# Expert feed-forward pipeline: cross-engine waits and Vector instruction order inside the slots

A Trainium2 kernel in raw Bass, reviewed for correctness before it was run.

## The reference

~~~python
import numpy as np
import jax
import jax.numpy as jnp
def _softmax(x, axis=-1):
    return jax.nn.softmax(x, axis=axis)
def _gelu(x):
    return jax.nn.gelu(x, approximate=True)
def _silu(x):
    return jax.nn.silu(x)
def _sigmoid(x):
    return jax.nn.sigmoid(x)
def _layernorm(x, axis=-1, eps=1e-05):
    m = jnp.mean(x, axis=axis, keepdims=True)
    v = jnp.var(x, axis=axis, keepdims=True)
    return (x - m) / jnp.sqrt(v + eps)
def _scatter_add(tgt, idx, src, axis=0):
    return tgt.at[idx].add(src)
def _segment_sum(src, seg, n):
    return jax.ops.segment_sum(src, seg, n)
kernel_name = 'mk_sandwich_d1_jaxref_r8_e0248d'
def setup_inputs(seed: int=0):
    np.random.seed(seed)
    _w = jnp.asarray
    def _L0_attn_setup():
        import jax, jax.numpy as jnp
        import numpy as np
        B, T, C = (4, 512, 128)
        key = jax.random.key(seed)
        ks = jax.random.split(key, 6)
        s = 1.0 / np.sqrt(C)
        x = jax.random.normal(ks[0], (B, T, C), dtype=jnp.float32)
        Wi = jax.random.uniform(ks[1], (C, C), jnp.float32, -s, s)
        bi = jax.random.uniform(ks[2], (C,), jnp.float32, -s, s)
        Wr = jax.random.uniform(ks[3], (C, C), jnp.float32, -s, s)
        br = jax.random.uniform(ks[4], (C,), jnp.float32, -s, s)
        cap_lambda = jax.random.uniform(ks[5], (1,), jnp.float32, 0.9, 0.999)
        return {'x': x, 'Wi': Wi, 'bi': bi, 'Wr': Wr, 'br': br, 'cap_lambda': cap_lambda}
    _L0_attn_in = _L0_attn_setup()
    def _L0_ffn_setup():
        import jax, jax.numpy as jnp
        import numpy as np
        E = 32
        K = 4
        H = 128
        I = 96
        ROUTED_SCALING_FACTOR = 1.0
        key = jax.random.key(seed)
        k0, k1, k2, k3, k4, k5 = jax.random.split(key, 6)
        return {'hidden_states': jax.random.normal(k0, (1, 256, H), jnp.float32), 'gate_w': jax.random.normal(k1, (E, H), jnp.float32) * 0.02, 'w1': jax.random.normal(k2, (E, H, I), jnp.float32) * 0.02, 'w3': jax.random.normal(k3, (E, H, I), jnp.float32) * 0.02, 'w2': jax.random.normal(k4, (E, I, H), jnp.float32) * 0.02, 'e_bias': jax.random.normal(k5, (E,), jnp.float32) * 0.02}
    _L0_ffn_in = _L0_ffn_setup()
    _d = {'L0_attn_x': _L0_attn_in['x'], 'L0_attn_Wi': _L0_attn_in['Wi'], 'L0_attn_bi': _L0_attn_in['bi'], 'L0_attn_Wr': _L0_attn_in['Wr'], 'L0_attn_br': _L0_attn_in['br'], 'L0_attn_cap_lambda': _L0_attn_in['cap_lambda'], 'L0_ffn_gate_w': _L0_ffn_in['gate_w'], 'L0_ffn_w1': _L0_ffn_in['w1'], 'L0_ffn_w3': _L0_ffn_in['w3'], 'L0_ffn_w2': _L0_ffn_in['w2'], 'L0_ffn_e_bias': _L0_ffn_in['e_bias']}
    _x0 = _d['L0_attn_x']
    _d['L0_attn_x'] = jax.random.normal(jax.random.fold_in(jax.random.key(seed), 1), (16, 256, 128), dtype=_x0.dtype)
    del _x0
    return _d
def reference(L0_attn_x, L0_attn_Wi, L0_attn_bi, L0_attn_Wr, L0_attn_br, L0_attn_cap_lambda, L0_ffn_gate_w, L0_ffn_w1, L0_ffn_w3, L0_ffn_w2, L0_ffn_e_bias):
    def _L0_attn_ref(x, Wi, bi, Wr, br, cap_lambda):
        import jax, jax.numpy as jnp
        import numpy as np
        B, T, C = (4, 512, 128)
        it = jax.nn.sigmoid(jnp.einsum('btc,dc->btd', x, Wi) + bi)
        rt = jax.nn.sigmoid(jnp.einsum('btc,dc->btd', x, Wr) + br)
        at = jnp.exp(-8.0 * jax.nn.softplus(cap_lambda) * rt)
        gx = jnp.sqrt(1.0 - at ** 2) * (it * x)
        def step(h, inp):
            a, g = inp
            h = a * h + g
            return (h, h)
        _, ys = jax.lax.scan(step, jnp.zeros((x.shape[0], x.shape[2]), x.dtype), (jnp.swapaxes(at, 0, 1), jnp.swapaxes(gx, 0, 1)))
        return jnp.swapaxes(ys, 0, 1)
    def _L0_ffn_ref(hidden_states, gate_w, w1, w3, w2, e_bias):
        import jax, jax.numpy as jnp
        import numpy as np
        E = 32
        K = 4
        H = 128
        I = 96
        ROUTED_SCALING_FACTOR = 1.0
        orig_shape = hidden_states.shape
        x = hidden_states.reshape(-1, orig_shape[-1])
        T = x.shape[0]
        router_logits = x @ gate_w.T
        scores = jax.nn.sigmoid(router_logits.astype(jnp.float32))
        _, topk_ids = jax.lax.top_k(scores + e_bias[None, :], K)
        topk_w = jnp.take_along_axis(scores, topk_ids, axis=1)
        topk_w = topk_w / jnp.sum(topk_w, axis=1, keepdims=True)
        combine = jnp.zeros((T, E), jnp.float32).at[jnp.arange(T)[:, None], topk_ids].add(topk_w)
        g = jnp.einsum('th,ehi->tei', x, w1)
        u = jnp.einsum('th,ehi->tei', x, w3)
        a = jax.nn.silu(g) * u * combine[:, :, None].astype(x.dtype)
        out = jnp.einsum('tei,eih->th', a, w2)
        out = out * ROUTED_SCALING_FACTOR
        return out.reshape(orig_shape)
    x = L0_attn_x
    x = x + _layernorm(_L0_attn_ref(_layernorm(x, axis=-1), L0_attn_Wi, L0_attn_bi, L0_attn_Wr, L0_attn_br, L0_attn_cap_lambda), axis=-1)
    x = x + _layernorm(_L0_ffn_ref(_layernorm(x, axis=-1), L0_ffn_gate_w, L0_ffn_w1, L0_ffn_w3, L0_ffn_w2, L0_ffn_e_bias), axis=-1)
    return x
_drawn_inputs = setup_inputs
def setup_inputs(seed=0):
    import zlib
    import numpy as np
    out = dict(_drawn_inputs(seed))
    spreads = {}
    factors = {'L0_attn_br': 4.451}
    for name, (base, spread) in spreads.items():
        noise = np.random.default_rng([zlib.crc32(name.encode()), seed]).standard_normal(out[name].shape)
        drawn = base * np.exp(spread * noise) if base else spread * noise
        out[name] = jnp.asarray(drawn.astype(out[name].dtype))
    for name, factor in factors.items():
        out[name] = (out[name] * factor).astype(out[name].dtype)
    return out
~~~

## The kernel before

This version passed the check below.

Parts that the change does not touch are left out, as marked.

~~~python
from contextlib import ExitStack
import concourse.bass as bass
from concourse import mybir
ALU = mybir.AluOpType
ACT = mybir.ActivationFunctionType
AX_X, AX_XY = mybir.AxisListType.X, mybir.AxisListType.XY
F32 = mybir.dt.float32
BF16 = mybir.dt.bfloat16
F16 = mybir.dt.float16
U32 = mybir.dt.uint32
I32 = mybir.dt.int32
P = 128
EPS = 1e-5
K = 4
GT = 4
HALVES = 2
SLOTS = 4
DVE_TABLES = 17
def sandwich_kernel(nc: bass.Bass, x, Wi, bi, Wr, br, cap, gate_w, w1, w3, w2, e_bias, out, xs, ys):
    B, T, C = x.shape
    E, _, I = w1.shape
    TILES = B * T // P
    G = TILES // GT
    GH = G // HALVES
    TH = TILES // HALVES
    GC = GT * P
    SEQ = T
    REGION = TH * P + P
    MAX_BLOCKS = ys[0].shape[0] // P
# ... lines 30 to 32 left out
    with ExitStack() as ctx:
        def sb(name, shape, dt=F32):
            return ctx.enter_context(nc.sbuf_tensor(name, shape, dt))
        def sem(name):
            return ctx.enter_context(nc.semaphore(name))
        bank = [ctx.enter_context(nc.psum_tensor(f"bank{i}", [P, 512], F32)) for i in range(8)]
# ... lines 39 to 90 left out
        xbT_h, xbT_l = sb("xbT_h", [C, 2, 2, P], F16), sb("xbT_l", [C, 2, 2, P], F16)
        act_t, silu2, act_a = (sb(n, [P, 2, 2, I]) for n in ("act_t", "silu2", "act_a"))
        act_h, act_l = sb("act_h", [P, 2, 2, I], F16), sb("act_l", [P, 2, 2, I], F16)
        aT, yb = sb("aT", [I, 2, 2, 2, P], F16), sb("yb", [P, 2, 2, C])
# ... lines 95 to 124 left out
        s_ys = [[sem(f"s_ys{h}_{p}") for p in range(2)] for h in range(HALVES)]
        b_xT, b_xh, b_xl, b_gu, b_tanh, b_silu, b_act, b_ah, b_al, b_aT, b_aTc, b_y, b_yc = (
            [sem(f"{n}{h}") for h in range(HALVES)] for n in (
                "b_xT", "b_xh", "b_xl", "b_gu", "b_tanh", "b_silu", "b_act", "b_ah", "b_al", "b_aT", "b_aTc", "b_y", "b_yc"))
        v_wmax, pe_wmax, v_wrow, pe_wrow, v_wscale, a_wh, v_wl = (sem(n) for n in (
            "v_wmax", "pe_wmax", "v_wrow", "pe_wrow", "v_wscale", "a_wh", "v_wl"))
# ... lines 131 to 256 left out
        def _(act):
# ... lines 258 to 304 left out
                act.activation(stdh[:], mvh[:, :, 1], ACT.Sqrt, bias=eps_c[:]).then_inc(a_stdh, 1)
            def std_second(g):
                act.wait_ge(v_var2, g + 1)
                act.activation(std2[:], mv2[:, :, 1], ACT.Sqrt, bias=eps_c[:]).then_inc(a_std2, 1)
            def norm_mixed(g):
                act.wait_ge(v_shifth, g + 1)
                ge(act, v_x1, g)
                norm(hn, lambda j: ps_h[:, j * P:(j + 1) * P], rstdh, shifth).then_inc(a_hn, 1)
            def norm_second(g):
                act.wait_ge(v_shift2, g + 1)
                ge(act, pe_x2T, g)
                ge(act, a_x2c, g)
                norm(xn2, lambda j: x_sb[:, bass.ds(g * GT + j, 1), :].rearrange("p a c -> p (a c)"),
                     rstd2, shift2).then_inc(a_xn2, 1)
            def copy_second(g):
                act.wait_ge(pe_x2T, g + 1)
                ge(act, pe_logit, g)
                act.copy(xn2T[:], ps_x2T[:]).then_inc(a_x2T, 1)
            def keep_second(g):
                act.wait_ge(a_xn2, g + 1)
                act.copy(xn2_all[:, bass.ds(g * GT, GT), :], xn2[:]).then_inc(a_x2c, 1)
            def scores(g):
                act.wait_ge(pe_logit, g + 1)
                ge(act, v_chosen, g)
                act.activation(th[:].rearrange("p j e -> p (j e)"), ps_logit[:, 0:GT * E], ACT.Tanh,
                               scale=0.5).then_inc(a_th, 1)
            def step(s, mix, nxt, old, sec, rt):
                if mix:
                    gates(s)
                if rt:
                    scores(s - 3)
                if mix:
                    retained(s)
                if nxt:
                    std_first(s + 1)
                if mix:
                    root(s)
                if old:
                    std_mixed(s - 1)
                if sec:
                    std_second(s - 2)
                if nxt:
                    norm_first(s + 1)
                if old:
                    norm_mixed(s - 1)
                if sec:
                    norm_second(s - 2)
                if nxt:
                    copy_first(s + 1)
                if sec:
                    copy_second(s - 2)
                    keep_second(s - 2)
            std_first(0)
            norm_first(0)
            copy_first(0)
            for s in range(4):
                step(s, True, True, s >= 1, s >= 2, s >= 3)
            with act.Fori(4, G - 1) as s:
                step(s, True, True, True, True, True)
            act.wait_ge(v_wscale, 1)
            for s in range(G - 1, G + 3):
                e = slice((s - G + 1) * E // 4, (s - G + 2) * E // 4)
                act.activation(w13_h[:, e, :, :], w13_raw[:, e, :, :], ACT.Identity, scale=wscale[:, 0:1])
                act.activation(w2_h[:, e, :], w2_raw[:, e, :], ACT.Identity, scale=wscale[0:I, 1:2]).then_inc(a_wh, 1)
                step(s, s < G, False, s <= G, s <= G + 1, True)
            for h in range(HALVES):
                most = steps_value(act, h)
                act.preload_act_table(ACT.Tanh)
                def slot(t, p, on):
                    o = 1 - p
                    if on[4]:
                        act.wait_ge(b_aT[h], t - 3)
                        if on[6]:
                            act.wait_ge(b_y[h], t - 5)
                        act.copy(aT[:, p, :, :, :].rearrange("i b f t -> i (b f t)"),
                                 ps_aT[p][0:I, :].bitcast(F16)[:, 0:4 * P]).then_inc(b_aTc[h], 1)
                    if on[0]:
                        act.wait_ge(b_xT[h], t + 1)
                        act.copy(xbT_h[:, p, :, :].rearrange("c b t -> c (b t)"), ps_xbT[p][:, 0:2 * P]).then_inc(b_xh[h], 1)
                    if on[5]:
                        act.wait_ge(b_yc[h], t - 4)
                        act.dma_start(ys[h][bass.ds((t - 5) * (2 * P), 2 * P), :].rearrange("(b p) c -> p b c", p=P),
                                      yb[:, o, :, :]).then_inc(s_ys[h][o], 16)
                    if on[1]:
                        act.wait_ge(b_gu[h], t)
                        act.activation(act_t[:, o, :, :], ps_gu[o][:, 0:4 * I].rearrange(
                            "t (b w i) -> t b w i", b=2, w=2)[:, :, 0, :], ACT.Tanh, scale=wscale[:, 2:3]).then_inc(b_tanh[h], 1)
                for t in range(6):
                    if h and t == 4:
                        wait_apart(act, b_y[h - 1], most_before * 2 + 6)
                    slot(t, t % 2, stages(t))
                most_before = most
                with act.Fori(1, most + 1) as q:
                    for p in range(2):
                        slot(q * 2 + 4 + p, p, stages())
                for t in range(5):
                    slot(most * 2 + 6 + t, t % 2, stages(left=t))
            for g in range(G):
                act.wait_ge(c_ve, g + 1)
                act.activation(std3[:, g % 2, :], mv3[:, g % 2, :, 1], ACT.Sqrt, bias=eps_c[:]).then_inc(c_std, 1)
        @block.vector
        def _(dve):
            def bn(source, st):
                for j in range(GT):
                    ins = dve.bn_stats(st[:, j, :], source(j))
                return ins
            def aggregate(st, mv):
                for j in range(GT):
                    ins = dve.bn_aggr(mv[:, j, :], st[:, j, :])
                return ins
            def x_tile(g):
                return lambda j: x_sb[:, bass.ds(g * GT + j, 1), :].rearrange("p a c -> p (a c)")
            def stats_first(g):
                wait_apart(dve, s_x, 16 * (g + 1))
                bn(x_tile(g), st1).then_inc(v_st1, 1)
            def var_first(g):
                wait_apart(dve, v_st1, g + 1)
                ge(dve, v_shift1, g)
                aggregate(st1, mv1).then_inc(v_var1, 1)
            def rstd(g, a_std, r, std, v_rstd):
                dve.wait_ge(a_std, g + 1)
                dve.reciprocal(r[:], std[:]).then_inc(v_rstd, 1)
            def shift(g, v_rstd, r, mv, out, v_shift):
                dve.wait_ge(v_rstd, g + 1)
                dve.scalar_tensor_tensor(out=out[:], in0=mv[:, :, 0], scalar=-1.0, in1=r[:],
                                         op0=ALU.mult, op1=ALU.mult).then_inc(v_shift, 1)
            def recur(g):
                dve.wait_ge(a_gate, g + 1)
                dve.scalar_tensor_tensor(out=gated[:], in0=ti[:], scalar=1.0, in1=xnT[:],
                                         op0=ALU.add, op1=ALU.mult).then_inc(v_gated, 1)
                dve.wait_ge(v_gated, g + 1)
                dve.tensor_tensor(gx[:], bq[:], gated[:], ALU.mult).then_inc(v_gx, 1)
            def scan(g):
                dve.wait_ge(v_gx, g + 1)
                ge(dve, pe_h, g)
                for t in range(0, GC, SEQ):
                    ins = dve.tensor_tensor_scan(hT[:, t:t + SEQ], at[:, t:t + SEQ], gx[:, t:t + SEQ], 0.0,
                                                 ALU.mult, ALU.add)
                ins.then_inc(v_scan, 1)
            def add_mixed(g):
                dve.wait_ge(a_hn, g + 1)
                dve.tensor_tensor(x_sb[:, bass.ds(g * GT, GT), :], x_sb[:, bass.ds(g * GT, GT), :], hn[:],
                                  ALU.add).then_inc(v_x1, 1)
            def choose(g):
                dve.wait_ge(a_th, g + 1)
                dve.scalar_tensor_tensor(out=biased[:], in0=th[:], scalar=0.5,
                                         in1=ebias_half[:].unsqueeze(1).to_broadcast([P, GT, E]),
                                         op0=ALU.mult, op1=ALU.add).then_inc(v_biased, 1)
            def best(g):
                wait_apart(dve, v_biased, g + 1)
# ... lines 455 to 473 left out
            def weights_chosen(g):
                dve.tensor_tensor(chosen[:], hot_all[:, bass.ds(g * GT, GT), :, :],
                                  th[:].unsqueeze(2).to_broadcast([P, GT, K, E]), ALU.mult).then_inc(v_chosen, 1)
            def count(g, reset=0):
                dve.wait_ge(v_mask, g + 1)
# ... lines 479 to 487 left out
            def rows(g):
                dve.wait_ge(v_pos, g + 1)
                dve.tensor_tensor(picked[:], hot_all[:, bass.ds(g * GT, GT), :, :],
                                  pos[:].unsqueeze(2).to_broadcast([P, GT, K, E]), ALU.mult).then_inc(v_picked, 1)
                dve.wait_ge(v_wsel, g + 1)
                dve.tensor_scalar(wscore[:], wsel[:], 0.5, 0.5, ALU.mult, ALU.add).then_inc(v_wscore, 1)
                wait_apart(dve, v_picked, g + 1)
                group = row_f[:, bass.ds(g * GT, GT), :]
# ... lines 496 to 503 left out
            def step(s, mix, nxt, old, sec, rt, between=None, before=None):
# ... lines 505 to 549 left out
                if rt:
# ... lines 551 to 553 left out
                    dve.tensor_tensor(wt_all[:, bass.ds((s - 3) * GT, GT), :], wscore[:],
                                      winv[:].unsqueeze(2).to_broadcast([P, GT, K]), ALU.mult).then_inc(v_wt, 1)
                if mix:
                    recur(s)
                if mix:
                    scan(s)
            def tables(h):
# ... lines 561 to 572 left out
                link(dve.tensor_copy(nblk[:], nblk_i[:]))
                link(dve.tensor_tensor_scan(cum[:], ones_e[:], nblk[:], 0.0, ALU.mult, ALU.add))
                link(dve.tensor_scalar(past[:], cum[:], iota_p[:], None, ALU.is_le))
                link(dve.tensor_tensor(past_n[:], past[:], nblk[:], ALU.mult))
                link(dve.tensor_reduce(tcol[:, 0:1], past[:], AX_X, ALU.add))
                link(dve.tensor_reduce(tcol[:, 1:2], past_n[:], AX_X, ALU.add))
                link(dve.tensor_scalar(tcol[:, 2:3], tcol[:, 0:1], float(E - 1), None, ALU.min))
                link(dve.tensor_tensor(tcol[:, 3:4], iota_p[:], tcol[:, 1:2], ALU.subtract))
                link(dve.tensor_scalar(tcol[:, 4:5], tcol[:, 3:4], float(P), None, ALU.mult))
                link(dve.scalar_tensor_tensor(out=tcol[:, 5:6], in0=tcol[:, 0:1], scalar=float(REGION), in1=tcol[:, 4:5],
                                              op0=ALU.mult, op1=ALU.add))
                dve.tensor_tensor(past_n[:], cnt[:], region_e[:], ALU.add).then_inc(v_tcol, 1)
                link(dve.tensor_scalar(steps_u[:, 0:1], cum[0:1, E - 1:E], -1.0 - 2.0 * SLOTS, None, ALU.add))
# ... lines 586 to 593 left out
                dve.scalar_tensor_tensor(out=pack[h][:], in0=past[:], scalar=float(P), in1=region_e[:],
                                         op0=ALU.mult, op1=ALU.subtract).then_inc(v_shift, 1)
            def result_rows(groups):
                for g in groups:
# ... lines 598 to 602 left out
                    dve.tensor_tensor(shifts[:], hot_all[:, g * GT:(g + 1) * GT, :, :],
                                      pack[h][:].unsqueeze(1).unsqueeze(1).to_broadcast([P, GT, K, E]),
                                      ALU.mult).then_inc(l_pack, 1)
                    dve.wait_ge(l_pack, n + 1)
                    dve.tensor_reduce(shift_f[:], shifts[:], AX_X, ALU.add).then_inc(l_pack, 1)
                    dve.wait_ge(l_pack, n + 2)
                    dve.tensor_tensor(row_ys[:, g * GT * K:(g + 1) * GT * K].rearrange("p (j k) -> p j k", j=GT),
                                      row_f[:, g * GT:(g + 1) * GT, :], shift_f[:], ALU.add).then_inc(v_pack, 1)
            def weights_max(part):
                dve.wait_ge(s_wexp[part], 16)
                raw = w13_raw[:, :, part, :] if part < 2 else w2_raw
                dve.tensor_reduce(wmax[0:raw.shape[0], part:part + 1], raw, AX_XY, ALU.max,
                                  apply_absolute_value=True).then_inc(v_wmax, 1)
            def weights_scale():
                n = [0]
                def link(ins):
                    n[0] += 1
                    ins.then_inc(v_wrow, 1)
                    dve.wait_ge(v_wrow, n[0])
                dve.wait_ge(pe_wmax, 1)
                link(dve.tensor_reduce(wtop3[:], ps_setup[0:1, 0:3 * P].rearrange("a (w p) -> a w p", w=3), AX_X, ALU.max))
                link(dve.tensor_scalar(wtop[:], wtop3[:, 1:3], 2.0 ** -60, None, ALU.max))
                link(dve.tensor_tensor(wtop[:, 0:1], wtop[:, 0:1], wtop3[:, 0:1], ALU.max))
                link(dve.tensor_scalar(wpow[:].bitcast(U32), wtop[:].bitcast(U32), 0x7F800000, None, ALU.bitwise_and))
                link(dve.tensor_scalar(wrow[:, 4:6], wpow[:], 2.0, None, ALU.mult))
                link(dve.reciprocal(wrow[:, 0:2], wrow[:, 4:6]))
                link(dve.tensor_copy(wrow[:, 2:3], wpow[:, 0:1]))
                link(dve.tensor_tensor(wrow[:, 6:7], wrow[:, 4:5], wrow[:, 4:5], ALU.mult))
                link(dve.tensor_tensor(wrow[:, 3:4], wrow[:, 6:7], wpow[:, 1:2], ALU.mult))
            def weights_rest(quarter):
                dve.wait_ge(a_wh, quarter + 1)
                e = slice(quarter * E // 4, (quarter + 1) * E // 4)
                dve.scalar_tensor_tensor(out=w13_l[:, e, :, :], in0=w13_raw[:, e, :, :], scalar=wscale[:, 0:1],
                                         in1=w13_h[:, e, :, :], op0=ALU.mult, op1=ALU.subtract)
                dve.scalar_tensor_tensor(out=w2_l[:, e, :], in0=w2_raw[:, e, :], scalar=wscale[0:I, 1:2],
                                         in1=w2_h[:, e, :], op0=ALU.mult, op1=ALU.subtract).then_inc(v_wl, 1)
            stats_first(0)
            var_first(0)
            dve.wait_ge(s_small, 64)
            dve.memset(decay[:, 4:5], 0.25)
            dve.wait_ge(s_decay, 1)
            dve.scalar_tensor_tensor(out=decay[:, 5:6], in0=decay[:, 0:1], scalar=0.0, in1=decay[:, 3:4],
                                     op0=ALU.max, op1=ALU.add).then_inc(l_tab, 1)
            dve.wait_ge(l_tab, 1)
            dve.tensor_scalar(decay[:, 5:6], decay[:, 5:6], -4.0, None, ALU.mult).then_inc(s_decay, 1)
            dve.wait_ge(s_setT, 1)
            dve.tensor_copy(wiT[:], ps_setup[:, 0:P])
            dve.tensor_copy(wrT[:], ps_setup[:, P:2 * P])
            dve.tensor_copy(gateT[:], ps_setup[:, 2 * P:2 * P + E]).then_inc(s_wT, 1)
            dve.wait_ge(s_const, 2)
            dve.tensor_copy(ident_h[:], ident[:]).then_inc(s_wT, 1)
            dve.tensor_scalar(ebias_half[:], ebias[:], 0.5, None, ALU.add).then_inc(v_ebias, 1)
            dve.wait_ge(v_ebias, 1)
            rstd(0, a_std1, rstd1, std1, v_rstd1)
            shift(0, v_rstd1, rstd1, mv1, shift1, v_shift1)
            for s in range(4):
                step(s, True, True, s >= 1, s >= 2, s >= 3,
                     between=[None, lambda: weights_max(0), lambda: (weights_max(1), weights_max(2)), weights_scale][s])
            with dve.Fori(4, GH + 3) as s:
                step(s, True, True, True, True, True)
            dve.wait_ge(pe_wrow, 1)
            dve.tensor_copy(wscale[:, 0:4], ps_setup[:, 0:4]).then_inc(v_wscale, 1)
            for s in range(GH + 3, G + 3):
                step(s, s < G, s + 1 < G, s <= G, s <= G + 1, True, between=lambda: weights_rest(s - G + 1),
                     before=[lambda: tables(0), None, lambda: result_rows((0, 1)), lambda: result_rows((2, 3))][s - G + 1])
            tables(1)
            for h in range(HALVES):
                most = steps_value(dve, h)
                if h:
                    result_rows(range(GH, G))
                def slot(t, q, p, on):
                    gu = ps_gu[p][:, 0:4 * I].rearrange("t (b w i) -> t b w i", b=2, w=2)
                    if on[2]:
                        dve.wait_ge(b_tanh[h], t - 1)
                        dve.scalar_tensor_tensor(out=silu2[:, p, :, :], in0=act_t[:, p, :, :], scalar=1.0,
                                                 in1=gu[:, :, 0, :], op0=ALU.add, op1=ALU.mult).then_inc(b_silu[h], 1)
                    if on[0]:
                        dve.wait_ge(b_xh[h], t + 1)
                        dve.tensor_tensor(xbT_l[:, p, :, :].rearrange("c b t -> c (b t)"), ps_xbT[p][:, 0:2 * P],
                                          xbT_h[:, p, :, :].rearrange("c b t -> c (b t)"), ALU.subtract).then_inc(b_xl[h], 1)
                    if on[2]:
                        dve.wait_ge(b_silu[h], t - 1)
                        if on[4]:
                            dve.wait_ge(b_al[h], t - 3)
                        dve.tensor_tensor(act_a[:, p, :, :], silu2[:, p, :, :], gu[:, :, 1, :], ALU.mult).then_inc(b_act[h], 1)
                    if on[2]:
                        dve.wait_ge(b_act[h], t - 1)
                        if on[4]:
                            dve.wait_ge(b_aT[h], t - 3)
                        dve.tensor_copy(act_h[:, p, :, :], act_a[:, p, :, :]).then_inc(b_ah[h], 1)
                        dve.wait_ge(b_ah[h], t - 1)
                        dve.tensor_tensor(act_l[:, p, :, :], act_a[:, p, :, :], act_h[:, p, :, :], ALU.subtract).then_inc(b_al[h], 1)
                    if on[4]:
                        dve.wait_ge(b_y[h], t - 3)
                        if on[6]:
                            dve.wait_ge(s_ys[h][p], q * 16)
                        dve.tensor_copy(yb[:, p, :, :].rearrange("t b c -> t (b c)"), ps_y[p][:, 0:2 * P]).then_inc(b_yc[h], 1)
                for t in range(6):
                    if h and t == 4:
                        for p in range(2):
                            wait_apart(dve, s_ys[0][p], most_before * 16 + 48)
                    slot(t, t // 2 - 2, t % 2, stages(t))
                most_before = most
                with dve.Fori(1, most + 1) as q:
                    for p in range(2):
                        slot(q * 2 + 4 + p, q, p, stages())
                for t in range(4):
                    slot(most * 2 + 6 + t, most + 1 + t // 2, t % 2, stages(left=t))
            def combine(g, h):
                b = g % 2
                n = [g * (K + 1)]
                def link(ins):
                    n[0] += 1
                    ins.then_inc(l_mix, 1)
                    wait_apart(dve, l_mix, n[0])
                if g >= 2:
                    dve.wait_ge(c_fin, g - 1)
                if g < G - 1:
                    dve.wait_ge(s_yk[g], 16 * GT * K)
                for k in range(K):
                    if g == G - 1:
                        dve.wait_ge(s_last[k], 16 * GT)
                    for j in range(GT):
                        t = g * GT + j
                        y = yk[h][:, t - h * TH, k, :]
                        if k == 0:
                            ins = dve.tensor_scalar(mix[:, b, j, :], y, wt_all[:, t, 0:1], None, ALU.mult)
                        else:
                            ins = dve.scalar_tensor_tensor(out=mix[:, b, j, :], in0=y, scalar=wt_all[:, t, k:k + 1],
                                                           in1=mix[:, b, j, :], op0=ALU.mult, op1=ALU.add)
                    link(ins)
                link(bn(lambda j: mix[:, b, j, :], st3))
                aggregate(st3, mv3[:, b, :, :]).then_inc(c_ve, 1)
                assert n[0] == (g + 1) * (K + 1)
            def finish(g):
                b = g % 2
                dve.wait_ge(c_std, g + 1)
                dve.reciprocal(rstd3[:, b, :], std3[:, b, :]).then_inc(c_rstd, 1)
                dve.wait_ge(c_rstd, g + 1)
                for j in range(GT):
                    dve.tensor_scalar(mix[:, b, j, :], mix[:, b, j, :], mv3[:, b, j, 0:1], rstd3[:, b, j:j + 1],
                                      ALU.subtract, ALU.mult).then_inc(s_fin, 1)
                dve.wait_ge(s_fin, GT * (g + 1))
                dve.tensor_tensor(x_sb[:, g * GT:(g + 1) * GT, :], mix[:, b, :, :], x_sb[:, g * GT:(g + 1) * GT, :],
                                  ALU.add).then_inc(c_fin, 1)
            dve.tensor_scalar(wt_all[:], wt_all[:], wscale[:, 3:4], None, ALU.mult).then_inc(v_wt, 1)
            dve.wait_ge(v_wt, G + 1)
            for g in range(G):
                combine(g, g // GH)
                if g:
                    finish(g - 1)
            finish(G - 1)
        @block.tensor
        def _(pe):
            pe.wait_ge(s_const, 2)
            pe.wait_ge(s_wmix, 48)
            pe.transpose(ps_setup[:, 0:P], wi_raw[:], ident[:])
            pe.transpose(ps_setup[:, P:2 * P], wr_raw[:], ident[:])
            pe.transpose(ps_setup[:, 2 * P:2 * P + E], gate_raw[:], ident[0:E, 0:E]).then_inc(s_setT, 1)
            def turn_first(g):
                pe.wait_ge(a_xn, g + 1)
# ... lines 764 to 778 left out
                pe.wait_ge(a_xn2, g + 1)
                ge(pe, a_x2T, g)
                for j in range(GT):
                    ins = pe.transpose(ps_x2T[:, j * P:(j + 1) * P], xn2[:, j, :], ident[:])
                ins.then_inc(pe_x2T, 1)
            def router(g):
                pe.wait_ge(a_x2T, g + 1)
                ge(pe, a_th, g)
                for j in range(GT):
                    ins = pe.matmul(ps_logit[:, j * E:(j + 1) * E], xn2T[:, j * P:(j + 1) * P], gateT[:],
                                    start=True, stop=True)
                ins.then_inc(pe_logit, 1)
            def positions(g, reset):
                pe.wait_ge(v_mask, g + 1)
                ge(pe, v_seen, g + reset)
                for j in range(GT):
                    dst = ps_pos[:, j * E:(j + 1) * E]
                    pe.matmul(dst, ones[:], seen[:], start=True, stop=False)
                    for i in range(j):
                        pe.matmul(dst, ones[:], mask[:, i, :], start=False, stop=False)
                    ins = pe.matmul(dst, before[:], mask[:, j, :], start=False, stop=True)
                ins.then_inc(pe_pos, 1)
            def tables(h):
                pe.wait_ge(v_seen, (h + 1) * GH + h)
                pe.matmul(ps_pos[:, 128:128 + E], ones[:], seen[:], start=True, stop=True).then_inc(pe_cnt, 1)
                pe.wait_ge(v_tcol, h + 1)
                pe.transpose(ps_setup[0:1, 0:P], tcol[:, 2:3], ident[:])
                pe.transpose(ps_setup[0:1, P:2 * P], tcol[:, 5:6], ident[:]).then_inc(pe_tab, 1)
            def step(s, mix, nxt, sec, rt, reset=0):
                if rt:
                    positions(s - 3, reset)
                if nxt:
                    turn_first(s + 1)
                if sec:
                    turn_second(s - 2)
                if mix:
                    mixed(s)
                if nxt:
                    mixer(s + 1)
                if sec:
                    router(s - 2)
            turn_first(0)
            pe.wait_ge(s_wT, 2)
            mixer(0)
            for s in range(4):
                step(s, True, True, s >= 2, s >= 3)
                if s == 2:
                    pe.wait_ge(v_wmax, 3)
                    for part in range(3):
                        ins = pe.transpose(ps_setup[0:1, part * P:(part + 1) * P], wmax[:, part:part + 1], ident[:])
                    ins.then_inc(pe_wmax, 1)
            pe.wait_ge(v_wrow, 9)
            pe.matmul(ps_setup[:, 0:4], ones_row[:], wrow[:, 0:4], start=True, stop=True).then_inc(pe_wrow, 1)
            with pe.Fori(4, GH + 3) as s:
                step(s, True, True, True, True)
            tables(0)
            for s in range(GH + 3, G + 3):
                step(s, s < G, s + 1 < G, s < G + 2, True, 1)
            tables(1)
            pe.wait_ge(v_wl, 4)
            experts = rows_loader(pe, "expert", 10, (0, 1, 2, 3, 6, 7, 8, 9))
            for h in range(HALVES):
                most = steps_value(pe, h)
                def slot(t, q, p, on, e_gu, e_y):
                    o = 1 - p
                    if on[0]:
                        for b in range(2):
                            pe.wait_ge(s_xb[h][2 * p + b], q * 16 + 48)
                            ins = pe.transpose(ps_xbT[p][:, b * P:(b + 1) * P], xb[:, 2 * p + b, :], ident[:])
                        ins.then_inc(b_xT[h], 1)
                    if on[1]:
                        pe.wait_ge(b_xl[h], t)
                        if on[3]:
                            pe.wait_ge(b_act[h], t - 2)
                        for b in range(2):
                            dst = ps_gu[o][:, b * 2 * I:(b + 1) * 2 * I]
                            w_h, w_l = (w13[:, bass.ds(e_gu[b], 1), f, :, :].rearrange("c a w i -> c (a w i)") for f in range(2))
                            pe.matmul(dst, xbT_h[:, o, b, :], w_h, start=True, stop=False)
                            pe.matmul(dst, xbT_h[:, o, b, :], w_l, start=False, stop=False)
                            ins = pe.matmul(dst, xbT_l[:, o, b, :], w_h, start=False, stop=True)
                        ins.then_inc(b_gu[h], 1)
                    if on[4]:
                        pe.wait_ge(b_aTc[h], t - 3)
                        if on[6]:
                            pe.wait_ge(b_yc[h], t - 5)
                        for b in range(2):
                            dst = ps_y[p][:, b * P:(b + 1) * P]
                            w_h, w_l = (w2s[:, bass.ds(e_y[b], 1), f, :].rearrange("i a c -> i (a c)") for f in range(2))
                            pe.matmul(dst, aT[:, p, b, 0, :], w_h, start=True, stop=False)
                            pe.matmul(dst, aT[:, p, b, 0, :], w_l, start=False, stop=False)
                            ins = pe.matmul(dst, aT[:, p, b, 1, :], w_h, start=False, stop=True)
                        ins.then_inc(b_y[h], 1)
                    if on[3]:
                        pe.wait_ge(b_al[h], t - 2)
                        aT16 = ps_aT[o][0:I, :].bitcast(F16)
                        for b in range(2):
                            for f, part in enumerate((act_h, act_l)):
                                at16 = (2 * b + f) * P
                                ins = pe.transpose(aT16[:, at16:at16 + P], part[:, o, b, :], ident_h[:])
                        ins.then_inc(b_aT[h], 1)
                def step(t, q, on0, on1):
                    if isinstance(q, int) and q == -2:
                        e = [None] * 6 + experts(expert_of[h], 0, E - 1)[0:2]
                    elif isinstance(q, int) and q == -1:
                        e = [None] * 4 + experts(expert_of[h], 2, E - 1)[0:4]
                    else:
                        e = experts(expert_of[h], q * SLOTS, E - 1)
                    e_y, e_gu = e[0:4], e[4:8]
                    slot(t, q, 0, on0, e_gu[0:2], e_y[0:2])
                    slot(t + 1, q, 1, on1, e_gu[2:4], e_y[2:4])
                for t in (0, 2, 4):
                    if h and t == 4:
                        wait_apart(pe, b_yc[h - 1], most_before * 2 + 6)
                    step(t, t // 2 - 2, stages(t), stages(t + 1))
                most_before = most
                with pe.Fori(1, most + 1) as q:
                    step(q * 2 + 4, q, stages(), stages())
                for t in (0, 2):
                    step(most * 2 + 6 + t, most + 1 + t // 2, stages(left=t), stages(left=t + 1))
_INS = ["L0_attn_x", "L0_attn_Wi", "L0_attn_bi", "L0_attn_Wr", "L0_attn_br", "L0_attn_cap_lambda",
        "L0_ffn_gate_w", "L0_ffn_w1", "L0_ffn_w3", "L0_ffn_w2", "L0_ffn_e_bias"]
def kernel(**inputs):
    import numpy as _np
    import concourse.bacc as _bacc
    from concourse import mybir as _mybir
    from concourse.bass_utils import run_bass_kernel_spmd as _run
    nc = _bacc.Bacc("TRN2", target_bir_lowering=False, num_devices=1)
    arrays, args = {}, []
    for name in _INS:
        a = _np.ascontiguousarray(inputs[name])
        arrays[f"in_{name}_dram"] = a
        args.append(nc.dram_tensor(f"in_{name}_dram", a.shape, _mybir.dt.from_np(a.dtype), kind="ExternalInput").ap())
    shape = inputs["L0_attn_x"].shape
    experts = inputs["L0_ffn_gate_w"].shape[0]
    fp32 = _mybir.dt.float32
    args.append(nc.dram_tensor("out_0_dram", shape, fp32, kind="ExternalOutput").ap())
    tokens = shape[0] * shape[1] // HALVES
    blocks = -(-(tokens * K // P + experts - 1) // SLOTS) * SLOTS
    for kind, rows in (("xs", (experts + 1) * (tokens + P)), ("ys", blocks * P)):
        args.append([nc.dram_tensor(f"{kind}{h}_dram", (rows, shape[2]), fp32, kind="Internal").ap() for h in range(HALVES)])
    sandwich_kernel(nc, *args)
    r = _run(nc, [arrays], core_ids=[0])
    return r.results[0]["out_0_dram"]
~~~

## The change

The expert stage runs as a software pipeline over pairs of blocks, with Tensor, Scalar and Vector engines each working through numbered slots. The change drops four waits whose ordering is meant to follow from other waits and from each engine's program order. To make one of them follow, the gated product `act_a` moves ahead of the `xbT_l` subtraction, so that `b_xl` also vouches for the release of `ps_gu`. The aim is fewer semaphore waits per slot with the same results.

~~~diff
--- before.py
+++ after.py
@@ -373,10 +373,8 @@
                 def slot(t, p, on):
                     o = 1 - p
                     if on[4]:
                         act.wait_ge(b_aT[h], t - 3)
-                        if on[6]:
-                            act.wait_ge(b_y[h], t - 5)
                         act.copy(aT[:, p, :, :, :].rearrange("i b f t -> i (b f t)"),
                                  ps_aT[p][0:I, :].bitcast(F16)[:, 0:4 * P]).then_inc(b_aTc[h], 1)
                     if on[0]:
                         act.wait_ge(b_xT[h], t + 1)
@@ -675,21 +673,19 @@
                     if on[2]:
                         dve.wait_ge(b_tanh[h], t - 1)
                         dve.scalar_tensor_tensor(out=silu2[:, p, :, :], in0=act_t[:, p, :, :], scalar=1.0,
                                                  in1=gu[:, :, 0, :], op0=ALU.add, op1=ALU.mult).then_inc(b_silu[h], 1)
+                    if on[2]:
+                        dve.wait_ge(b_silu[h], t - 1)
+                        if on[4]:
+                            dve.wait_ge(b_al[h], t - 3)
+                        dve.tensor_tensor(act_a[:, p, :, :], silu2[:, p, :, :], gu[:, :, 1, :], ALU.mult).then_inc(b_act[h], 1)
                     if on[0]:
                         dve.wait_ge(b_xh[h], t + 1)
                         dve.tensor_tensor(xbT_l[:, p, :, :].rearrange("c b t -> c (b t)"), ps_xbT[p][:, 0:2 * P],
                                           xbT_h[:, p, :, :].rearrange("c b t -> c (b t)"), ALU.subtract).then_inc(b_xl[h], 1)
                     if on[2]:
-                        dve.wait_ge(b_silu[h], t - 1)
-                        if on[4]:
-                            dve.wait_ge(b_al[h], t - 3)
-                        dve.tensor_tensor(act_a[:, p, :, :], silu2[:, p, :, :], gu[:, :, 1, :], ALU.mult).then_inc(b_act[h], 1)
-                    if on[2]:
                         dve.wait_ge(b_act[h], t - 1)
-                        if on[4]:
-                            dve.wait_ge(b_aT[h], t - 3)
                         dve.tensor_copy(act_h[:, p, :, :], act_a[:, p, :, :]).then_inc(b_ah[h], 1)
                         dve.wait_ge(b_ah[h], t - 1)
                         dve.tensor_tensor(act_l[:, p, :, :], act_a[:, p, :, :], act_h[:, p, :, :], ALU.subtract).then_inc(b_al[h], 1)
                     if on[4]:
@@ -847,10 +843,8 @@
                             ins = pe.transpose(ps_xbT[p][:, b * P:(b + 1) * P], xb[:, 2 * p + b, :], ident[:])
                         ins.then_inc(b_xT[h], 1)
                     if on[1]:
                         pe.wait_ge(b_xl[h], t)
-                        if on[3]:
-                            pe.wait_ge(b_act[h], t - 2)
                         for b in range(2):
                             dst = ps_gu[o][:, b * 2 * I:(b + 1) * 2 * I]
                             w_h, w_l = (w13[:, bass.ds(e_gu[b], 1), f, :, :].rearrange("c a w i -> c (a w i)") for f in range(2))
                             pe.matmul(dst, xbT_h[:, o, b, :], w_h, start=True, stop=False)
@@ -858,10 +852,8 @@
                             ins = pe.matmul(dst, xbT_l[:, o, b, :], w_h, start=False, stop=True)
                         ins.then_inc(b_gu[h], 1)
                     if on[4]:
                         pe.wait_ge(b_aTc[h], t - 3)
-                        if on[6]:
-                            pe.wait_ge(b_yc[h], t - 5)
                         for b in range(2):
                             dst = ps_y[p][:, b * P:(b + 1) * P]
                             w_h, w_l = (w2s[:, bass.ds(e_y[b], 1), f, :].rearrange("i a c -> i (a c)") for f in range(2))
                             pe.matmul(dst, aT[:, p, b, 0, :], w_h, start=True, stop=False)
~~~

## The check

The check is the build for the chip, then a run in the instruction-level simulator with its race detector on. The run must end, and the outputs must be finite and agree with the reference within bounds. The ways it can end:

A. it passes
B. a data race: two accesses to the same memory (SBUF, PSUM or DRAM) that nothing orders, a PSUM bank conflict among them
C. a semaphore race: a wait that different increments can meet, or an increment or clear that is not ordered with a wait and can change what the wait sees
D. deadlock or hang: instructions wait on each other for ever, whether the build finds the cycle, the simulator stops, or the run times out
E. NaN or inf turns up in an output or on the way
F. wrong values: finite, but they differ from the reference by more than the check allows
G. a read of memory that was never written or still holds another tile's data, or an access out of bounds
H. the build refuses the kernel: no space, an operand or instruction that the hardware rules do not allow, or a check of the builder such as low-precision accumulation
I. the chip stops the program with an error

## The review, before the run

Notation: N = 2·most + 6 pairs per half. Slot t handles xT(t), gu(t-1), silu/act(t-2), aT(t-3) and y(t-4). The body of `stages` is not shown. The counts fix it: `b_y` must reach `most_before * 2 + 6`, and slots N..N+3 form the drain on PE and DVE. So `on[0]` is false in the drain, while `on[2]` stays true at slots N and N+1.

**Wait on `b_act` before the gu matmuls (removed).** gu(t-1) overwrites the `ps_gu[o]` that DVE read for pair t-3.
- PE still waits `b_xl[h] >= t`, which is xbT_l(t-1) in DVE slot t-1.
- In the new order act_a(t-3) precedes it in that same slot. The kernel already relies on a later increment covering earlier instructions of one engine, as in the `wiT`/`wrT`/`gateT` copies.
- ACT's tanh read is covered through `b_tanh`.
- The only drain slot with gu is N, and it waits on xbT_l(N-1), which exists. Safe.

**Wait on `b_y` before ACT's aT copy (removed).** `aT[:, p]` was read by y(t-6). ACT waits `b_aT[h], t - 3`, which is aT(t-4) in PE slot t-1. PE issues y(t-5) before it there and y(t-6) a slot earlier. The Trainium skill's TensorE page says matmuls finish in program order. Safe, drain included.

**Wait on `b_yc` before the y matmuls (removed).** `ps_y[p]` was read by DVE for pair t-6. PE waits `b_aTc >= t-3`, whose copy is in ACT slot t. ACT slot t-1 waited `b_yc[h], t - 5` before its output DMA. `on[5]` holds at slot 5 and throughout the drain. Safe.

**Wait on `b_aT` before `act_h` (removed).** act_h(t-2) and act_l(t-2) overwrite buffers read by PE's transposes aT(t-4), the last work of PE slot t-1.
- Steady state: DVE waits `b_xh >= t+1`. ACT slot t passes `act.wait_ge(b_aT[h], t - 3)` before producing xh(t), so the order holds through ACT.
- Drain, slot N: `on[0]` is false, so that `b_xh` wait is not executed. What DVE still knows:
  - `b_tanh >= N-1` is ACT slot N-1. It implies gu(N-2) in PE slot N-1, and ACT's own earlier wait was only `b_aT >= N-4`, pair N-5.
  - `b_y >= N-4`, from DVE slot N-1, is y(N-5) in PE slot N-1. PE issues the `on[4]` block before the `on[3]` block, so aT(N-4) comes after it.
  - `b_xh >= N`, from slot N-1, reaches only xT(N-1) on PE.
  - `b_silu`, `b_act`, `b_al` and `b_ah` are DVE's own.
  
  Nothing reaches aT(N-4). It reads `part[:, o, b, :]` of the same parity that `dve.tensor_copy(act_h[:, p, :, :], ...)` now overwrites.
- Slot N+1 repeats this. `b_tanh >= N` implies gu(N-1) and aT(N-4), and `b_y >= N-3` implies y(N-4). aT(N-3), at the end of PE slot N, is unordered against act_h(N-1) and act_l(N-1).

Timing probably hides this: four short transposes against a copy and two DVE operations. Values would then stay right, but no semaphore chain orders the write after the read. A happens-before detector should report it in the first half's drain.

**Other checks.**
- `act_a` reuse keeps `b_al >= t-3`; `silu2` to `act_a` keeps `b_silu`.
- `xbT_l[p]` reuse is covered because `b_tanh >= t-1` implies gu(t-2) finished.
- `ps_xbT[p]` is rewritten only after PE's earlier `b_xl >= t-1`.
- `ps_aT[o]` is rewritten after `b_aTc >= t-3`.
- The half transition keeps its explicit waits.
- No increment changed, so no count is short. The moved `act_a` waits on nothing that depends on xbT_l(t), so no cycle appears.
- Shapes, dtypes, initialisation and arithmetic are unchanged.

Least trust: the `act_h`/`act_l` writes in the first two drain slots.

A 17%, B 76%, C 2%, D 2%, E 0.5%, F 1.5%, G 0.5%, H 0.3%, I 0.2%.

Forecast: B.

## The result

The version failed with a data race.

~~~text
RaceCondition: Single-core race (core 0)
WRITE(act_h) without proper synchronization with prior op READ(act_h) which is PE instruction #944, but this WRITE is only synchronized with PE instructions through #943.
Prior Instruction I-4347 :  PE Matmult wait:S[b_al0]>=R[PE_tmp_4344] out=[dt.float16@bank4_set:[[1024, 96], [1, 128]]] in=[dt.float16@ident_h_set:[[128, 128], [1, 128]], dt.float16@act_h_set:[[384, 128], [1, 96]]] start_tensor_calc=True stop_tensor_calc=True is_transpose=True tile_size=(128, 128) tile_position=(0, 0) 
Current Instruction I-2953 : DVE TensorCopy wait:S[b_act0]>=R[DVE_tmp_2943] out=[dt.float16@act_h_set:[[384, 128], [1, 192]]] in=[dt.float32@act_a_set:[[384, 128], [1, 192]]]  update:S[b_ah0]++1
~~~

## The repair

A later version passed the same check. Against the failing version:

~~~diff
--- before.py
+++ after.py
@@ -679,18 +679,20 @@
                         if on[4]:
                             dve.wait_ge(b_al[h], t - 3)
                         dve.tensor_tensor(act_a[:, p, :, :], silu2[:, p, :, :], gu[:, :, 1, :], ALU.mult).then_inc(b_act[h], 1)
                     if on[0]:
                         dve.wait_ge(b_xh[h], t + 1)
                         dve.tensor_tensor(xbT_l[:, p, :, :].rearrange("c b t -> c (b t)"), ps_xbT[p][:, 0:2 * P],
                                           xbT_h[:, p, :, :].rearrange("c b t -> c (b t)"), ALU.subtract).then_inc(b_xl[h], 1)
                     if on[2]:
                         dve.wait_ge(b_act[h], t - 1)
+                        if not on[0]:
+                            dve.wait_ge(b_aT[h], t - 3)
                         dve.tensor_copy(act_h[:, p, :, :], act_a[:, p, :, :]).then_inc(b_ah[h], 1)
                         dve.wait_ge(b_ah[h], t - 1)
                         dve.tensor_tensor(act_l[:, p, :, :], act_a[:, p, :, :], act_h[:, p, :, :], ALU.subtract).then_inc(b_al[h], 1)
                     if on[4]:
                         dve.wait_ge(b_y[h], t - 3)
                         if on[6]:
                             dve.wait_ge(s_ys[h][p], q * 16)
                         dve.tensor_copy(yb[:, p, :, :].rearrange("t b c -> t (b c)"), ps_y[p][:, 0:2 * P]).then_inc(b_yc[h], 1)
                 for t in range(6):
~~~

## Why

**Fault.** The change deleted two lines in front of the Vector engine's write of `act_h`:

`if on[4]:`
`dve.wait_ge(b_aT[h], t - 3)`

They ordered `dve.tensor_copy(act_h[:, p, :, :], act_a[:, p, :, :])` for pair t-2 after PE's transposes of pair t-4. Those transposes read the same half of the buffer through `part[:, o, b, :]`.

**Why the order mostly survives.** While `on[0]` holds, DVE runs `dve.wait_ge(b_xh[h], t + 1)` first. ACT signals that count only after `act.wait_ge(b_aT[h], t - 3)` in its own slot t. The deleted wait was implied there.

**Where it does not.** Let N = most * 2 + 6. `stages` is left out above, but the counts give N pairs: `b_y` must reach `most_before * 2 + 6`. In slots N and N+1 no new pair enters, so `on[0]` is false and the `b_xh` wait is skipped, while `on[2]` still writes `act_h`. The order of events at slot N:

1. In DVE slot N-1, `dve.wait_ge(b_y[h], t - 3)` asks for N-4, which is y(N-5). PE issues that group in its slot N-1.
2. The next PE work in that slot is the `on[3]` block: aT(N-4), whose first transpose carries the `b_al` wait.
3. In DVE slot N, before the copy, `b_tanh >= N-1` reaches back only to gu(N-2). PE issued that before y(N-5) in the same slot. `b_silu`, `b_al` and `b_act` are raised by DVE itself.
4. DVE therefore knows PE up to the last y(N-5) matmul, and then writes `act_h`.

**Match with the tool.** The reader, #944, is a transpose of `act_h` that waits on `b_al0`, so it is the first of an aT group. The write is ordered "only" through #943, one instruction earlier, which fits the last y matmul. The names `b_al0`, `b_act0` and `b_ah0` place it in the first half. Both waits take register values, so neither instruction is in the fixed first six slots. The message alone does not separate the `Fori` body from the drain; the repair does. Slot N+1 has a gap of the same shape; slot N comes first on DVE.

**Repair.** Two added lines cure it: `if not on[0]:` and `dve.wait_ge(b_aT[h], t - 3)`. At slot N the wait asks for N-3, the increment on the last transpose of aT(N-4). At slot N+1 it asks for N-2, which is aT(N-3). That increment closes a group reading both `act_h` and `act_l`, and the `act_l` write follows on DVE, so both buffers are covered. This is a real ordering edge, not a silenced check. It cannot close a cycle at slot N: aT(N-4) needs act_l(N-4), which DVE made in slot N-2, and follows y(N-5) on PE, which DVE waited for in slot N-1. Slot N+1 is the same one pair later.

The wait is added only where `on[0]` is false, and that version passed. The steady slots therefore needed nothing more for this check.

**Unrelated lines.** The removed `b_y` wait on ACT, the removed `b_act` and `b_yc` waits on PE, and the `act_a` multiply moved ahead of the `xbT_l` subtraction all stay in the passing version. The move plays no part here: the `b_xh` wait preceded the `act_h` copy in the old order as well.

**Not settled.** The run stopped at the first report. Slot N+1, the `act_l` write and the second half carry the same gap by reading, but no separate report shows them. No run shows whether the values would have come out wrong.

## On a chip

The ordering is missing on a chip too: the Trainium skill's "The Big Picture" page says the engines run their own instruction streams and synchronise only through semaphores. If the Vector engine got ahead, PE would transpose a later pair's `act_h` or `act_l` and the expert output of the earlier pair would be wrong, with nothing in the code to detect it. By the code, PE has only four transposes left at that point while DVE has several operations to go, so timing may usually hide it; nothing shown measures this.

## The review in hindsight

The forecast, the cause and the place were all right. The deciding step was not stopping at the steady state. After finding that the order runs through `b_xh`, the review asked where that wait is missing: "`on[0]` is false, so that `b_xh` wait is not executed".

It then listed the other `b_` semaphores DVE has waited on by slot N, with counts for those that other engines raise. It placed `b_y >= N-4` on PE just before aT(N-4), because "PE issues the `on[4]` block before the `on[3]` block". The tool's #943 and #944 fit that boundary.

The other three removed waits, which the review judged safe, stay removed in the version that passed. The remark that timing probably hides the race was marked as a guess and remains one. No real flaw shows.

## What to carry to other kernels

When a wait is removed because another wait implies it, check that the other wait runs in every trip where the protected write runs. In a software pipeline, redo the argument for the fill and drain slots, where the stage conditions differ: a guarantee borrowed from the load stage ends when loading ends. List what the writer knows of the reader's engine just before the write, as semaphore counts turned into that engine's program order, and see whether the last read lies inside it. Program order serves there only where the engine finishes its instructions in order; DMAs issued in order need not finish in order. A repair can then be limited to the slots where the chain is broken.
